# A change to a kernel

A Trainium2 kernel in raw Bass for eight cores. Each change is traced through the code before it is run; then its result is given, and at the end why.

## The inputs

The reference program's inputs, by name, type and shape, before any split over the cores:

~~~text
L0_attn_x: float32 [2, 4096, 4096]
L0_attn_Wq: float32 [4096, 4096]
L0_attn_Wk: float32 [128, 4096]
L0_attn_Wv: float32 [128, 4096]
L0_attn_Wo: float32 [4096, 4096]
L0_ffn_base_W: float32 [4096, 4096]
L0_ffn_router_W: float32 [8, 4096]
L0_ffn_lora_A: float32 [8, 4096, 16]
L0_ffn_lora_B: float32 [8, 16, 4096]
~~~

## The kernel

This version passes the check below. Parts that the changes do not touch are left out, as marked.

~~~python
import contextlib
import numpy as np
import concourse.bass as bass
import concourse.mybir as mybir
from concourse.bass_utils import run_bass_kernel_spmd
F32 = mybir.dt.float32
BF16 = mybir.dt.bfloat16
AF = mybir.ActivationFunctionType
ALU = mybir.AluOpType
D = 4096
DH = 128
H = 32
TOWN = 1024
TEXT = 1536
NT = 8
NTX = 12
OC = 512
NSLAB = D // OC
EPS = 1e-5
SCALE = 1.0 / float(np.sqrt(DH))
NCORES = 8
XO = [2, 3, 4, 5, 6, 7, 8, 9, 0, 1, 10, 11]
NQF = 4
UNITS = ([(h, 0) for h in range(NQF)] + [(h, 1) for h in range(NQF)]
         + [(h, f) for h in range(NQF, H) for f in range(2)])
UNIT_AT = {u: n for n, u in enumerate(UNITS)}
NSTEP = 64
GAPS = [5, 5, 3, 5, 4, 2, 4, 3]
LAST_FILL = -(-(len(UNITS) - 2 * NQF) * 32 // sum(GAPS))
GAPS_END = [2, 2, 1, 1, 1, 1, 1, 1]
D_EARLY = 30
BK = [6, 7, 0, 1, 2, 3, 4, 5]
def _rope_cache(S=4096, Dh=DH, base=10000.0):
    inv_freq = 1.0 / base ** (np.arange(0, Dh, 2, dtype=np.float32) / Dh)
    t = np.arange(S, dtype=np.float32)
    f = np.outer(t, inv_freq)
    cos = np.zeros((S, Dh), dtype=np.float32)
    sin = np.zeros((S, Dh), dtype=np.float32)
    cos[:, 0::2] = np.cos(f); cos[:, 1::2] = np.cos(f)
    sin[:, 0::2] = np.sin(f); sin[:, 1::2] = np.sin(f)
    return cos, sin
def _rope_places():
    out = [([], [], []) for _ in range(NSTEP)]
    done, u = 0, 2 * NQF
    for i in range(LAST_FILL):
        for k, n in enumerate(GAPS):
            done += n
            while u < len(UNITS) and done >= 32 * (u - 2 * NQF + 1):
                out[i][0 if k < 2 else 1 if k < 7 else 2].append(u)
                u += 1
    assert u == len(UNITS)
    return out
def build_program():
    nc = bass.Bass("TRN2", target_bir_lowering=False)
    def din(name, shape, dt=F32):
        return nc.dram_tensor(name, list(shape), dt, kind="ExternalInput").ap()
# ... lines 57 to 60 left out
    wo_p = din("wo_p", (32 * 128, D))
    base_p = din("base_p", (32 * 128, D))
    ra_p = din("ra_p", (128, 32 * 136))
    b_all = din("b_all", (128, D))
    cos_o = din("cos_o", (128, TOWN))
    sin_o = din("sin_o", (128, TOWN))
    cos_h = din("cos_h", (128, 512))
    sin_h = din("sin_h", (128, 512))
    kbias = din("kbias", (128, 24))
    alphas = din("alphas", (128, 16))
    identity = din("identity", (128, 128))
    out_hbm = nc.dram_tensor("out", [TOWN, D], F32, kind="ExternalOutput").ap()
    x1_dram = nc.dram_tensor("x1_scratch", [TOWN, D], BF16, kind="Internal").ap()
    R1 = 16384 + 64
    R2 = R1 + 65536
    W0 = R2 + 65536
    X0 = W0 + 4 * 8192
    CONST = X0 + 47168
    def sb(name, shape, dt, off):
        return nc.alloc_sbuf_tensor_at(name, list(shape), dt, offset=off)
    ln1T = sb("ln1T", (128, 32, TOWN), BF16, R1)
    y = sb("y", (128, NT, D), BF16, R1)
    xst = [sb(f"xst{i}", (128, D), F32, R2 + 16384 * i) for i in range(2)]
    xt = [sb(f"xt{i}", (128, D), BF16, R2 + 32768 + 8192 * i) for i in range(2)]
    lnh = [sb(f"lnh{i}", (128, 32, 128), BF16, R2 + 49152 + 8192 * i) for i in range(2)]
    attn_T = sb("attn_T", (128, 32, TOWN), BF16, R2)
    ln2T = sb("ln2T", (128, 32, TOWN), BF16, R2)
    woff = [W0 + 8192 * i for i in range(4)] + [X0, X0 + 8192]
    wq_s = [sb(f"wq{i}", (128, 32, 128), BF16, woff[i]) for i in range(4)]
    wp_s = [sb(f"wp{i}", (128, 8, OC), BF16, woff[i]) for i in range(6)]
    wk_s = sb("wk_s", (128, 32, 128), BF16, X0)
    wv_s = sb("wv_s", (128, 32, 128), BF16, X0 + 8192)
    sig = [sb(f"sig{i}", (128, 6, 512), BF16, X0 + 6144 * i) for i in range(2)]
    bl = [sb(f"bl{i}", (128, 2, 2, 128), BF16, X0 + 12288 + 1024 * i) for i in range(2)]
    at1 = [sb(f"at1_{i}", (128, 128), F32, X0 + 14336 + 512 * i) for i in range(2)]
    at2 = [sb(f"at2_{i}", (128, 128), F32, X0 + 15360 + 512 * i) for i in range(2)]
    q_s = [sb(f"q{i}", (128, 2, TOWN), BF16, X0 + 16384 + 4096 * i) for i in range(3)]
    cosh_s = sb("cosh_s", (128, 512), F32, X0 + 16384 + 8192)
    sinh_s = sb("sinh_s", (128, 512), F32, X0 + 16384 + 10240)
    kT = sb("kT", (128, TEXT), BF16, X0 + 28672)
    v1 = sb("v1", (128, NTX, 130), BF16, X0 + 31744)
    coso_s = sb("coso_s", (128, TOWN), F32, X0 + 34880)
    sino_s = sb("sino_s", (128, TOWN), F32, X0 + 38976)
    rt1 = sb("rt1", (128, 512), F32, X0 + 43072)
    rt2 = sb("rt2", (128, 512), F32, X0 + 45120)
    ra_s = sb("ra_s", (128, 32, 136), BF16, X0 + 16384)
    xre = [sb(f"xre{i}", (128, D), BF16, X0 + 25088 + 8192 * i) for i in range(2)]
    brd = [sb(f"brd{i}", (128, OC), BF16, X0 + 41472 + 1024 * i) for i in range(2)]
    midgT = sb("midgT", (128, NT, 128), BF16, X0 + 43520)
    midg = [sb(f"midg{i}", (128, 128), BF16, X0 + 45568 + 256 * i) for i in range(2)]
    bny_a = sb("bny_a", (128, 4, 8, 6), F32, X0 + 46080)
    OST = [X0 + 4096 * i for i in range(4)] + [X0 + 16384, X0 + 20480]
    ost = [sb(f"ost{i}", (128, 1024), F32, OST[i]) for i in range(6)]
    identB = sb("identB", (128, 128), BF16, CONST)
    kbias_s = sb("kbias_s", (128, 24), F32, CONST + 256)
    alpha_s = sb("alpha_s", (128, 4, 2, 2), F32, CONST + 352)
    eps_s = sb("eps_s", (128, 1), F32, CONST + 416)
    bnf = [sb(f"bnf{i}", (128, 8, 6), F32, CONST + 448 + 192 * i) for i in range(2)]
    bny_b = sb("bny_b", (128, 4, 8, 6), F32, CONST + 832)
    small = sb("small", (128, 78), F32, CONST + 1600)
    mv = [small[:, 2 * i:2 * i + 2] for i in range(4)]
    lnv = [small[:, 8 + i:9 + i] for i in range(4)]
    rstd = [small[:, 12 + i:13 + i] for i in range(4)]
    nmr = [small[:, 16 + i:17 + i] for i in range(4)]
    rc4 = small[:, 20:24].rearrange("p (a b) -> p a b", a=2)
    u4 = [small[:, 24 + 4 * i:28 + 4 * i].rearrange("p (a b) -> p a b", a=2) for i in range(2)]
    u12 = [small[:, 32 + 2 * i:34 + 2 * i] for i in range(2)]
    m8 = small[:, 36:44]
# ... lines 129 to 135 left out
    ps_all = es.enter_context(nc.psum_tensor("ps_all", [128, 4096], F32))
    ps = [ps_all[:, 512 * i:512 * (i + 1)] for i in range(8)]
    psb = [p.bitcast(BF16) for p in ps]
    def bny(t):
        return bny_a[:, t, :, :] if t < 4 else bny_b[:, t - 4, :, :]
    sem = lambda name: nc.alloc_semaphore(name=name)
    s_ident = sem("s_ident")
    s_cst = sem("s_cst")
    s_rope = sem("s_rope")
    s_one = sem("s_one")
    s_x = [[sem(f"s_x{b}{p}") for p in range(2)] for b in range(2)]
    s_wkv = sem("s_wkv")
    s_w = [sem(f"s_w{i}") for i in range(6)]
    s_ra = sem("s_ra")
    s_brd = [sem("s_brd0"), sem("s_brd1")]
    s_xre = [sem("s_xre0"), sem("s_xre1")]
    s_x1w = [sem("s_x1w0"), sem("s_x1w1")]
    s_x1r = [sem("s_x1r0"), sem("s_x1r1")]
    s_out = [sem(f"s_out{i}") for i in range(6)]
    s_ch = sem("s_ch")
    s_var = sem("s_var")
    s_lnl = sem("s_lnl")
    s_rs = sem("s_rs")
    s_nm = sem("s_nm")
    s_apv = sem("s_apv")
    s_aps = sem("s_aps")
    s_t1 = sem("s_t1")
    s_t1e = sem("s_t1e")
    s_kv = sem("s_kv")
    s_kfree = sem("s_kfree")
    s_kr = sem("s_kr")
    s_ve = sem("s_ve")
    s_q = sem("s_q")
    s_qf = sem("s_qf")
# ... lines 170 to 177 left out
    s_pev = sem("s_pev")
    s_wf = sem("s_wf")
    s_v1 = sem("s_v1")
    s_r1 = sem("s_r1")
    s_n1 = sem("s_n1")
    s_ap1 = sem("s_ap1")
    s_add = sem("s_add")
    s_v2 = sem("s_v2")
    s_r2 = sem("s_r2")
    s_ap2 = sem("s_ap2")
    s_t2 = sem("s_t2")
    s_t2e = sem("s_t2e")
    s_rt = sem("s_rt")
    s_dl = sem("s_dl")
    s_ex = sem("s_ex")
    s_mg = sem("s_mg")
    s_mt = sem("s_mt")
    s_mte = sem("s_mte")
    s_ymm = sem("s_ymm")
    s_yev = sem("s_yev")
    s_vf = sem("s_vf")
    s_rf = sem("s_rf")
    s_nf = sem("s_nf")
    s_apf = sem("s_apf")
    s_fadd = sem("s_fadd")
    def x_at(k):
        return 16 * (k // 2 + 1)
    def w_head(h):
        return 16 * (h // 4 + 1)
    def w_piece(p):
        return 16 * ((8 if p % 6 < 4 else 0) + p // 6 + 1)
    def last_unit(h):
        return UNIT_AT[(h, 1)]
    def ln_of(d, k):
        if k < 8:
            return ln1T[:, d, k * 128:(k + 1) * 128]
        return lnh[k & 1][:, d, :]
    def sync_body(e):
        def x_tile(k):
            if k >= 2:
                e.wait_ge(s_apv, k - 1)
                e.wait_ge(s_aps, k - 1)
            for p in range(2):
                e.dma_start(out=xst[k & 1][:, 2048 * p:2048 * (p + 1)],
                            in_=x_ext[XO[k] * 128:(XO[k] + 1) * 128, 2048 * p:2048 * (p + 1)]
                            ).then_inc(s_x[k & 1][p], 16)
# ... lines 224 to 232 left out
        for k in range(3, NTX):
            x_tile(k)
        for t in range(NT):
            e.wait_ge(s_add, t + 1)
            e.dma_start(out=x1_dram[t * 128:(t + 1) * 128, :], in_=y[:, t, :]).then_inc(s_x1w[t & 1], 16)
        for t in range(2):
            if t == 0:
                e.wait_ge(s_x1w[0], 64)
                e.wait_ge(s_x1w[1], 64)
            e.dma_start(out=xre[t][:, :], in_=x1_dram[t * 128:(t + 1) * 128, :]).then_inc(s_x1r[t], 16)
        for t in range(NT):
            for p in range(4):
                n = 4 * t + p
                e.wait_ge(s_fadd, n + 1)
                e.dma_start(out=out_hbm[t * 128:(t + 1) * 128, 1024 * p:1024 * (p + 1)],
                            in_=ost[n % 6][:, :]).then_inc(s_out[n % 6], 16)
            if t + 2 < NT:
                e.dma_start(out=xre[t & 1][:, :], in_=x1_dram[(t + 2) * 128:(t + 3) * 128, :]
                            ).then_inc(s_x1r[t & 1], 16)
        for i in range(6):
            e.wait_ge(s_out[i], 16 * ((32 - i + 5) // 6))
        e.nop()
    def gpsimd_body(e):
        def head(h):
            e.dma_start(out=wq_s[h % 4].rearrange("p a b -> p (a b)"),
                        in_=wq_p[h * 128:(h + 1) * 128, :]).then_inc(s_w[h % 4], 16)
        def piece(p):
            src = wo_p if p < 32 else base_p
            r = (p % 32) * 128
            if p >= 6:
                s, k = (p - 6) // 4, (p - 6) % 4
                if k < 3:
                    e.wait_ge(s_wf, 3 * s + k + 1)
                elif s < 8:
                    e.wait_ge(s_pmm, 8 * (s + 1))
                else:
                    e.wait_ge(s_ymm, 8 * (s - 7))
            e.dma_start(out=wp_s[p % 6].rearrange("p a b -> p (a b)"),
                        in_=src[r:r + 128, :]).then_inc(s_w[p % 6], 16)
        def rider(s):
            if s >= 2:
                e.wait_ge(s_ymm, 8 * (s - 1))
            e.dma_start(out=brd[s & 1][:, :], in_=b_all[:, s * OC:(s + 1) * OC]).then_inc(s_brd[s & 1], 16)
        def residual(t):
            if t >= 2:
                e.wait_ge(s_add, t - 1)
            e.dma_start(out=xre[t & 1][:, :], in_=x_ext[(t + 2) * 128:(t + 3) * 128, :]
                        ).then_inc(s_xre[t & 1], 16)
        e.dma_start(out=identB[:, :], in_=identity[:, :]).then_inc(s_ident, 16)
        e.wait_ge(s_x[0][1], x_at(0))
        e.dma_start(out=wk_s.rearrange("p a b -> p (a b)"), in_=wk_p[:, :]).then_inc(s_wkv, 16)
        e.dma_start(out=wv_s.rearrange("p a b -> p (a b)"), in_=wv_p[:, :]).then_inc(s_wkv, 16)
        for h in range(NQF):
            e.wait_ge(s_x[h & 1][1], x_at(h + 2))
            head(h)
        for h in range(4, H):
            e.wait_ge(s_q, last_unit(h - 4) + 1)
            head(h)
        for p in range(4):
            e.wait_ge(s_q, last_unit(28 + p) + 1)
            piece(p)
        e.wait_ge(s_at, NSTEP)
        piece(4)
        piece(5)
        e.dma_start(out=ra_s.rearrange("p a b -> p (a b)"), in_=ra_p[:, :]).then_inc(s_ra, 16)
        rider(0)
        rider(1)
        residual(0)
        residual(1)
        for p in range(6, 34):
            piece(p)
        for t in range(2, 5):
            residual(t)
        for p in range(34, 38):
            piece(p)
        for t in range(5, NT):
            residual(t)
        for p in range(38, 64):
            piece(p)
            s = (p - 38) // 4 + 2
            if (p - 38) % 4 == 3 and s < NSLAB:
                rider(s)
    def tensor_body(e):
        def q_units(units):
            for h, f in units:
                u = UNIT_AT[(h, f)]
                bank = ps[6 + (u & 1)]
                if u >= 2:
                    e.wait_ge(s_qf, u - 1)
                if f == 0:
                    e.wait_ge(s_w[h % 4], w_head(h))
                if u in (0, NQF):
                    e.wait_ge(s_t1e, 16 * (f + 1))
                for d in range(32):
                    m = e.matmul(bank[:, :], wq_s[h % 4][:, d, :], ln1T[:, d, 512 * f:512 * (f + 1)],
                                 start=(d == 0), stop=(d == 31))
                    if d == 31:
                        m.then_inc(s_q)
                    yield
        def fill(gen, n):
            for _ in range(n):
                next(gen, None)
# ... lines 335 to 376 left out
        def scores(i, j):
            hp, c = i // 4, i % 4
            n = 6 * i + j
            if j == 0 and c == 0:
                e.wait_ge(s_qr, last_unit(2 * hp + 1) + 1)
            if n >= 3:
                e.wait_ge(s_sig, n - 2)
            e.matmul(ps[n % 3].rearrange("p (h q) -> p h q", h=2),
                     kT[:, 256 * c + 128 * j:256 * c + 128 * j + 128],
                     q_s[hp % 3][:, :, 256 * c:256 * c + 256], start=True, stop=True).then_inc(s_sc)
        def av(i, h):
            c = i % 4
# ... lines 389 to 401 left out
        def at_transposes(i):
            e.wait_ge(s_bl, 4 * (i + 1))
            if i >= 1:
                e.wait_ge(s_ate, i)
            for h in range(2):
                for qh in range(2):
                    n = 2 * h + qh
                    m = e.transpose(psb[5][:, n * 128:(n + 1) * 128], bl[i & 1][:, h, qh, :], identB[:, :])
            m.then_inc(s_at)
        def o_mm(s, t, d):
            p = 4 * s + d // 8
            if t == 0 and d % 8 == 0:
                e.wait_ge(s_w[p % 6], w_piece(p))
            if d == 0 and s > 0:
                e.wait_ge(s_pev, 8 * (s - 1) + t + 1)
            m = e.matmul(ps[BK[t]][:, :], attn_T[:, d, t * 128:(t + 1) * 128], wp_s[p % 6][:, d % 8, :],
                         start=(d == 0), stop=(d == 31))
            if d == 31:
                m.then_inc(s_pmm)
            elif t == 7 and d % 8 == 7:
                m.then_inc(s_wf)
        def o_early(t):
            if t < 2:
                e.wait_ge(s_qf, len(UNITS))
            for d in range(D_EARLY):
                if d == 0 or d == 28:
                    e.wait_ge(s_ate, 56 if d == 0 else 60)
                o_mm(0, t, d)
                yield
        def o_first_two():
            yield from o_early(0)
            yield from o_early(1)
# ... lines 434 to 485 left out
        def t2_fill(r, f):
            i = 4 * r + f
            if f == 0:
                e.wait_ge(s_ap2, r + 1)
            e.wait_ge(s_pev, 56 + (i & 1) + 1) if i < 2 else e.wait_ge(s_t2e, i - 1)
            for j in range(8):
                d = 8 * f + j
                m = e.transpose(psb[6 + (i & 1)][:, j * 128:(j + 1) * 128], y[:, r, d * 128:(d + 1) * 128],
                                identB[:, :])
            m.then_inc(s_t2)
        def router(r):
            e.wait_ge(s_t2e, 4 * (r + 1))
            if r == 0:
                e.wait_ge(s_ra, 16)
                e.wait_ge(s_pev, 56 + 3)
            else:
                e.wait_ge(s_mg, r)
            for d in range(32):
                m = e.matmul(ps[0][:, 0:136], ln2T[:, d, r * 128:(r + 1) * 128], ra_s[:, d, :],
                             start=(d == 0), stop=(d == 31))
            m.then_inc(s_rt)
        def mid_transpose(r):
            e.wait_ge(s_mg, r + 1)
            e.wait_ge(s_pev, 56 + 4) if r == 0 else e.wait_ge(s_mte, r)
            e.transpose(psb[1][:, 0:128], midg[r & 1][:, :], identB[:, :]).then_inc(s_mt)
        def b_bank(s, t):
            return ps[2 + t % 4] if s == 0 else ps[BK[t]]
        def b_mm(s, t, d):
            p = 32 + 4 * s + d // 8
            if t == 0 and d % 8 == 0:
                e.wait_ge(s_w[p % 6], w_piece(p))
            if d == 0:
                if s == 0:
                    e.wait_ge(s_pev, 56 + 5 + t) if t < 4 else e.wait_ge(s_yev, t - 3)
                elif s == 1:
                    e.wait_ge(s_yev, 8)
                else:
                    e.wait_ge(s_yev, 8 * (s - 1) + t + 1)
            m = e.matmul(b_bank(s, t)[:, :], ln2T[:, d, t * 128:(t + 1) * 128], wp_s[p % 6][:, d % 8, :],
                         start=(d == 0), stop=False)
            if t == 7 and d % 8 == 7 and d < 31:
                m.then_inc(s_wf)
        def b_rider(s, t):
            if t == 0:
                e.wait_ge(s_brd[s & 1], 16 * (s // 2 + 1))
            if s == 0:
                e.wait_ge(s_mte, t + 1)
            e.matmul(b_bank(s, t)[:, :], midgT[:, t, :], brd[s & 1][:, :],
                     start=False, stop=True).then_inc(s_ymm)
        for t in range(NT):
            for d in range(32):
                o_mm(NSLAB - 1, t, d)
            if t == 4:
                for f in range(4):
# ... lines 540 to 547 left out
        for t in range(NT):
            r = t + 2
            for d in range(8):
                b_mm(0, t, d)
            if r < NT:
                t2_fill(r, 0)
                t2_fill(r, 1)
            for d in range(8, 16):
                b_mm(0, t, d)
            if r < NT:
                t2_fill(r, 2)
            for d in range(16, 24):
                b_mm(0, t, d)
            if r < NT:
                t2_fill(r, 3)
            for d in range(24, 32):
                b_mm(0, t, d)
            if r < NT:
                router(r)
            if t + 1 < NT:
                mid_transpose(t + 1)
            b_rider(0, t)
        for s in range(1, NSLAB - 1):
            for k in range(4):
                for t in range(NT):
                    for d in range(8 * k, 8 * k + 8):
                        b_mm(s, t, d)
                    if k == 3:
                        b_rider(s, t)
        for t in range(NT):
            for d in range(32):
                b_mm(NSLAB - 1, t, d)
            b_rider(NSLAB - 1, t)
    def vector_body(e):
        ch = 0
        def step(inst):
            nonlocal ch
            inst.then_inc(s_ch)
            ch += 1
        def k_rope(k):
            kb = ps[2 + (k & 1)]
            own = k < 8
            c0 = (k if own else k - 8) * 128
            cs, sn = (coso_s, sino_s) if own else (cosh_s, sinh_s)
            e.wait_ge(s_kv, k + 1)
            if k == 0:
                e.wait_ge(s_rope, 64)
            e.tensor_mul(rt1[:, 0:128], kb[:, 0:128], cs[:, c0:c0 + 128])
# ... lines 596 to 600 left out
        def q_rope(u):
            h, f = UNITS[u]
            bank = ps[6 + (u & 1)]
            c0 = 512 * f
            hp = h // 2
            if hp >= 3:
                e.wait_ge(s_sc, 6 * (4 * (hp - 3) + 4))
            e.wait_ge(s_q, u + 1)
            e.tensor_mul(rt1[:, :], bank[:, :], coso_s[:, c0:c0 + 512])
            e.tensor_mul(rt2[0:64, :], bank[64:128, :], sino_s[64:128, c0:c0 + 512])
            e.tensor_mul(rt2[64:128, :], bank[0:64, :], sino_s[0:64, c0:c0 + 512]).then_inc(s_qf)
            e.wait_ge(s_qf, u + 1)
            e.tensor_add(q_s[hp % 3][:, h & 1, c0:c0 + 512], rt1[:, :], rt2[:, :]).then_inc(s_qr)
# ... lines 614 to 618 left out
        for k in range(NTX + 2):
            if k < NTX:
                p, b = k & 1, xst[k & 1]
                for j in range(8):
                    if j % 4 == 0:
                        e.wait_ge(s_x[p][j // 4], x_at(k))
                    m = e.bn_stats(bnf[p][:, j, :], b[:, j * 512:(j + 1) * 512])
                step(m)
                e.wait_ge(s_ch, ch)
                e.bn_aggr(mv[p][:, :], bnf[p][:, :, :]).then_inc(s_var)
            if k >= 2:
                k_rope(k - 2)
            if k < NTX:
                e.wait_ge(s_rs, k + 1)
                e.tensor_scalar(nmr[p][:, :], mv[p][:, 0:1], rstd[p][:, :], -1.0,
                                ALU.mult, ALU.mult).then_inc(s_nm)
                if k >= 2:
                    e.wait_ge(s_t1, 4 * (k - 1))
                e.tensor_scalar(xt[p][:, 0:2048], b[:, 0:2048], mv[p][:, 0:1], rstd[p][:, :],
                                ALU.subtract, ALU.mult).then_inc(s_apv)
            if 5 <= k:
# ... lines 640 to 646 left out
        def blend(i, h):
# ... lines 648 to 650 left out
            e.wait_ge(s_av, n + 1)
            step(e.reciprocal(rc4[:, :, :], sums))
            e.wait_ge(s_ch, ch)
            step(e.tensor_mul(u4[w][:, :, :], rc4[:, :, :], alpha_s[:, c, :, :]))
            e.wait_ge(s_ch, ch)
            step(e.tensor_add(u12[w][:, :], u4[w][:, :, 0], u4[w][:, :, 1]))
            for qh in range(2):
                step(e.tensor_scalar(at1[qh][:, :], ps[3 + qh][:, 0:128], u4[w][:, qh, 0:1], None, ALU.mult))
            for qh in range(2):
                e.wait_ge(s_ch, ch - 1 + qh)
                step(e.scalar_tensor_tensor(at2[qh][:, :], ps[3 + qh][:, 129:257], u12[w][:, qh:qh + 1],
                                            at1[qh][:, :], ALU.mult, ALU.add))
            if h == 0 and i >= 2:
                e.wait_ge(s_at, i - 1)
            for qh in range(2):
                e.wait_ge(s_ch, ch - 1 + qh)
                e.scalar_tensor_tensor(bl[i & 1][:, h, qh, :], ps[3 + qh][:, 258:386], u4[w][:, qh, 1:2],
                                       at2[qh][:, :], ALU.mult, ALU.add).then_inc(s_bl)
        e.wait_ge(s_cst, 32)
# ... lines 670 to 678 left out
        def y_stats(s, t):
            e.wait_ge(s_pev, 8 * s + t + 1)
            step(e.bn_stats(bny(t)[:, s, :], y[:, t, s * OC:(s + 1) * OC]))
        for s in range(NSLAB - 1):
            for t in range(NT):
                y_stats(s, t)
        def choose(r):
            lg = ps[0][:, 128:136]
            e.wait_ge(s_rt, r + 1)
            step(e.max(m8[:, :], lg))
            e.wait_ge(s_ch, ch)
            e.tensor_scalar(dlg[:, :], lg, m8[:, 0:1], None, ALU.subtract).then_inc(s_dl)
            e.wait_ge(s_ex, r + 1)
            step(e.scalar_tensor_tensor(gate[:, :], lg, m8[:, 1:2], edl[:, :], ALU.is_ge, ALU.mult))
            e.wait_ge(s_ch, ch)
            step(e.reduce_sum(gsum[:, :], gate[:, :], mybir.AxisListType.X))
            e.wait_ge(s_ch, ch)
            step(e.reciprocal(rgs[:, :], gsum[:, :]))
            e.wait_ge(s_ch, ch)
            step(e.tensor_scalar(w8[:, :], gate[:, :], rgs[:, :], 2.0, ALU.mult, ALU.mult))
            e.wait_ge(s_ch, ch)
            if r >= 2:
                e.wait_ge(s_mt, r - 1)
            e.tensor_mul(midg[r & 1].rearrange("p (a b) -> p a b", a=8),
                         ps[0][:, 0:128].rearrange("p (a b) -> p a b", a=8),
                         w8[:, :].unsqueeze(2).broadcast_to([128, 8, 16])).then_inc(s_mg)
        for t in range(NT + 1):
            p = t & 1
            if t < NT:
                y_stats(NSLAB - 1, t)
                e.wait_ge(s_ch, ch)
                e.bn_aggr(mv[p][:, :], bny(t)).then_inc(s_v1)
            if t >= 1:
                u = t - 1
# ... lines 713 to 715 left out
            if t < NT:
                e.wait_ge(s_r1, t + 1)
                e.tensor_scalar(nmr[p][:, :], mv[p][:, 0:1], rstd[p][:, :], -1.0,
                                ALU.mult, ALU.mult).then_inc(s_n1)
            if t >= 1:
                e.wait_ge(s_add, u + 1)
                for j in range(8):
                    m = e.bn_stats(bnf[u & 1][:, j, :], y[:, u, j * 512:(j + 1) * 512])
                step(m)
                e.wait_ge(s_ch, ch)
                e.bn_aggr(mv[2 + (u & 1)][:, :], bnf[u & 1][:, :, :]).then_inc(s_v2)
                e.wait_ge(s_r2, u + 1)
                e.wait_ge(s_x1w[u & 1], 16 * (u // 2 + 1))
                e.tensor_scalar(y[:, u, :], y[:, u, :], mv[2 + (u & 1)][:, 0:1], rstd[2 + (u & 1)][:, :],
                                ALU.subtract, ALU.mult).then_inc(s_ap2)
            if t >= 3:
                choose(t - 3)
        choose(6)
        choose(7)
        def z_stats(s, t):
            e.wait_ge(s_yev, 8 * s + t + 1)
            step(e.bn_stats(bny(t)[:, s, :], y[:, t, s * OC:(s + 1) * OC]))
        for s in range(NSLAB - 1):
            for t in range(NT):
                z_stats(s, t)
        def last_add(t, p):
            n = 4 * t + p
            e.wait_ge(s_apf, n + 1)
            if p == 0:
                e.wait_ge(s_x1r[t & 1], 16 * (t // 2 + 1))
            o = ost[n % 6]
            e.tensor_add(o[:, :], o[:, :], xre[t & 1][:, 1024 * p:1024 * (p + 1)]).then_inc(s_fadd)
        for t in range(NT + 1):
            p = t & 1
            if t < NT:
                z_stats(NSLAB - 1, t)
                e.wait_ge(s_ch, ch)
                e.bn_aggr(mv[p][:, :], bny(t)).then_inc(s_vf)
            if t >= 1:
                last_add(t - 1, 0)
            if t < NT:
                e.wait_ge(s_rf, t + 1)
                e.tensor_scalar(nmr[p][:, :], mv[p][:, 0:1], rstd[p][:, :], -1.0,
                                ALU.mult, ALU.mult).then_inc(s_nf)
            if t >= 1:
                for q in range(1, 4):
                    last_add(t - 1, q)
    def scalar_body(e):
        nln = 0
        def rstd_of(i):
            nonlocal nln
            e.activation(out=lnv[i][:, :], in_=mv[i][:, 1:2], func=AF.Ln, bias=eps_s[:, :]).then_inc(s_lnl)
            nln += 1
            e.wait_ge(s_lnl, nln)
            return e.activation(out=rstd[i][:, :], in_=lnv[i][:, :], func=AF.Exp, scale=-0.5)
        e.wait_ge(s_one, 1)
        for k in range(NTX + 1):
            if k < NTX:
# ... lines 774 to 777 left out
                if k >= 2:
                    e.wait_ge(s_t1, 4 * (k - 1))
                e.activation(out=xt[p][:, 2048:4096], in_=xst[p][:, 2048:4096], func=AF.Identity,
                             scale=rstd[p][:, :], bias=nmr[p][:, :]).then_inc(s_aps)
                for f in range(4):
                    i = 4 * k + f
                    dst = (ln1T[:, 8 * f:8 * f + 8, k * 128:(k + 1) * 128] if k < 8
                           else lnh[k & 1][:, 8 * f:8 * f + 8, :])
                    if k >= 10 and f == 0:
                        e.wait_ge(s_kv, k - 1)
                    e.wait_ge(s_t1, i + 1)
                    e.activation(out=dst, in_=psb[i & 1].rearrange("p (a b) -> p a b", a=8),
                                 func=AF.Copy).then_inc(s_t1e)
            if k >= 1:
                e.wait_ge(s_kv, k)
                e.activation(out=v1[:, XO[k - 1], 1:129], in_=ps[4 + ((k - 1) & 1)][:, 0:128],
                             func=AF.Copy).then_inc(s_ve)
        def sigmoid(i, j):
            n = 6 * i + j
            c = i % 4
            if j == 0 and i >= 2:
                e.wait_ge(s_av, 2 * (i - 1))
            e.wait_ge(s_sc, n + 1)
            e.activation(out=sig[i & 1][:, j, :], in_=ps[n % 3], func=AF.Sigmoid, scale=SCALE,
                         bias=kbias_s[:, c * 6 + j:c * 6 + j + 1]).then_inc(s_sig)
        def at_evict(i):
            hp, c = i // 4, i % 4
            e.wait_ge(s_at, i + 1)
            e.activation(out=attn_T[:, 2 * hp:2 * hp + 2, 256 * c:256 * c + 256],
                         in_=psb[5][:, 0:512].rearrange("p (h q) -> p h q", h=2),
                         func=AF.Copy).then_inc(s_ate)
        e.wait_ge(s_cst, 32)
        for j in range(6):
# ... lines 811 to 821 left out
        def o_evict(s, t):
            e.wait_ge(s_pmm, 8 * s + t + 1)
            e.activation(out=y[:, t, s * OC:(s + 1) * OC], in_=ps[BK[t]], func=AF.Copy).then_inc(s_pev)
        def norm1(t):
            p = t & 1
            e.wait_ge(s_v1, t + 1)
            rstd_of(p).then_inc(s_r1)
            e.wait_ge(s_n1, t + 1)
            e.activation(out=y[:, t, :], in_=y[:, t, :], func=AF.Identity, scale=rstd[p][:, :],
                         bias=nmr[p][:, :]).then_inc(s_ap1)
        def norm2(t):
            e.wait_ge(s_v2, t + 1)
            rstd_of(2 + (t & 1)).then_inc(s_r2)
        def t2_evict(r):
            for f in range(4):
                i = 4 * r + f
                e.wait_ge(s_t2, i + 1)
                e.activation(out=ln2T[:, 8 * f:8 * f + 8, r * 128:(r + 1) * 128],
                             in_=psb[6 + (i & 1)].rearrange("p (a b) -> p a b", a=8),
                             func=AF.Copy).then_inc(s_t2e)
        def expo(r):
            e.wait_ge(s_dl, r + 1)
            e.activation(out=edl[:, :], in_=dlg[:, :], func=AF.Exp).then_inc(s_ex)
        def mid_evict(r):
            e.wait_ge(s_mt, r + 1)
            e.activation(out=midgT[:, r, :], in_=psb[1][:, 0:128], func=AF.Copy).then_inc(s_mte)
        def z_evict(s, t):
            bank = ps[2 + t % 4] if s == 0 else ps[BK[t]]
            e.wait_ge(s_ymm, 8 * s + t + 1)
            e.activation(out=y[:, t, s * OC:(s + 1) * OC], in_=bank, func=AF.Copy).then_inc(s_yev)
        for s in range(NSLAB - 1):
            for t in range(NT):
                o_evict(s, t)
        L = NSLAB - 1
        o_evict(L, 0)
        norm1(0)
        o_evict(L, 1)
        o_evict(L, 2)
        norm1(1)
        o_evict(L, 3)
        norm2(0)
        o_evict(L, 4)
        norm1(2)
        t2_evict(0)
        o_evict(L, 5)
# ... lines 867 to 873 left out
        for i in range(4, NT + 1):
# ... lines 875 to 877 left out
            if i >= 5:
                z_evict(0, i - 5)
            t2_evict(i - 2)
            norm2(i - 1)
            expo(i - 3)
        mid_evict(5)
        z_evict(0, 4)
        t2_evict(7)
        expo(6)
        mid_evict(6)
        z_evict(0, 5)
        expo(7)
        mid_evict(7)
        z_evict(0, 6)
        z_evict(0, 7)
        for s in range(1, NSLAB - 1):
            for t in range(NT):
                z_evict(s, t)
        for t in range(NT):
            p = t & 1
            z_evict(NSLAB - 1, t)
            e.wait_ge(s_vf, t + 1)
            rstd_of(p).then_inc(s_rf)
            e.wait_ge(s_nf, t + 1)
            for q in range(4):
                n = 4 * t + q
                if n >= 6:
                    e.wait_ge(s_out[n % 6], 16 * (n // 6))
                e.activation(out=ost[n % 6][:, :], in_=y[:, t, 1024 * q:1024 * (q + 1)], func=AF.Identity,
                             scale=rstd[p][:, :], bias=nmr[p][:, :]).then_inc(s_apf)
    block = nc.Block()
    with block:
        block.sync(sync_body)
        block.gpsimd(gpsimd_body)
        block.tensor(tensor_body)
        block.vector(vector_body)
        block.scalar(scalar_body)
    es.close()
    return nc
def _pieces(wT):
    return np.ascontiguousarray(wT.reshape(4, 8, 128, 8, 512).transpose(3, 0, 2, 1, 4).reshape(32 * 128, D))
def _host_inputs(inputs):
    x = np.asarray(inputs["L0_attn_x"])
    Wq = np.asarray(inputs["L0_attn_Wq"]); Wk = np.asarray(inputs["L0_attn_Wk"])
    Wv = np.asarray(inputs["L0_attn_Wv"]); Wo = np.asarray(inputs["L0_attn_Wo"])
    baseW = np.asarray(inputs["L0_ffn_base_W"]); routerW = np.asarray(inputs["L0_ffn_router_W"])
    loraA = np.asarray(inputs["L0_ffn_lora_A"]); loraB = np.asarray(inputs["L0_ffn_lora_B"])
    wq_p = np.ascontiguousarray(Wq.reshape(H, 128, 32, 128).transpose(0, 3, 2, 1).reshape(H * 128, D))
    wk_p = np.ascontiguousarray(Wk.reshape(128, 32, 128).transpose(2, 1, 0).reshape(128, D))
    wv_p = np.ascontiguousarray(Wv.reshape(128, 32, 128).transpose(2, 1, 0).reshape(128, D))
    wo_p = _pieces(Wo.T)
    base_p = _pieces(baseW.T)
    ra = np.concatenate([loraA.transpose(1, 0, 2).reshape(D, 128), routerW.T], axis=1)
    ra_p = np.ascontiguousarray(ra.reshape(32, 128, 136).transpose(1, 0, 2).reshape(128, 32 * 136))
    b_all = np.ascontiguousarray(loraB.reshape(128, D))
    cos, sin = _rope_cache()
    sinx = np.concatenate([sin[:, 64:], -sin[:, :64]], axis=1)
    identity = np.eye(128, dtype=np.float32)
    lin = np.linspace(0.0, 1.0, 256, dtype=np.float32)
    in_maps = []
    for core in range(NCORES):
        b, q = core // 4, core % 4
        t0 = 1024 * q
        lo = max(0, t0 - 256); hi = min(4096, t0 + 1280)
        rows = slice(lo - (t0 - 256), hi - (t0 - 256))
        x_ext_a = np.zeros((TEXT, D), dtype=np.float32)
        x_ext_a[rows] = x[b, lo:hi]
        cosk = np.zeros((TEXT, DH), dtype=np.float32)
        sink = np.zeros((TEXT, DH), dtype=np.float32)
        cosk[rows] = cos[lo:hi]
        sink[rows] = sinx[lo:hi]
        own = slice(256, 1280)
        halo = np.r_[0:256, 1280:1536]
        kbias_a = np.zeros((128, 24), dtype=np.float32)
        if q == 3:
            kbias_a[:, 3 * 6 + 4] = -30000.0
            kbias_a[:, 3 * 6 + 5] = -30000.0
        alpha_a = np.zeros((128, 4, 2, 2), dtype=np.float32)
        for c in range(4):
            a = lin.copy()
            if q == 0 and c == 0:
                a = np.ones(256, dtype=np.float32)
            for qh in range(2):
                alpha_a[:, c, qh, 0] = 1.0 - a[qh * 128:(qh + 1) * 128]
                alpha_a[:, c, qh, 1] = a[qh * 128:(qh + 1) * 128]
        in_maps.append({
            "x_ext": x_ext_a, "wq_p": wq_p, "wk_p": wk_p, "wv_p": wv_p, "wo_p": wo_p,
            "base_p": base_p, "ra_p": ra_p, "b_all": b_all,
            "cos_o": np.ascontiguousarray(cosk[own].T), "sin_o": np.ascontiguousarray(sink[own].T),
            "cos_h": np.ascontiguousarray(cosk[halo].T), "sin_h": np.ascontiguousarray(sink[halo].T),
            "kbias": kbias_a, "alphas": alpha_a.reshape(128, 16), "identity": identity,
        })
    return in_maps
def kernel(**inputs):
    in_maps = _host_inputs(inputs)
    nc = build_program()
    res = run_bass_kernel_spmd(nc, in_maps, core_ids=list(range(NCORES)))
    out = np.empty((2, 4096, D), dtype=np.float32)
    for core in range(NCORES):
        b, q = core // 4, core % 4
        out[b, 1024 * q:1024 * (q + 1)] = res.results[core]["out"]
    return out
~~~

## The check

Each version is built for the chip and then run in the instruction-level simulator with its race detector on. The run must end, and the outputs must be finite and agree with the reference within bounds. A version can fail by a data race, a semaphore race, a deadlock, NaN or inf, wrong values, a read of memory that it has not written, or a refusal by the build. The simulator fills memory that was never written with NaN and refuses most reads of bytes that still belong to an earlier tile.

## Change 1, to the kernel above

~~~diff
--- before.py
+++ after.py
@@ -29,6 +29,8 @@
 LAST_FILL = -(-(len(UNITS) - 2 * NQF) * 32 // sum(GAPS))
 GAPS_END = [2, 2, 1, 1, 1, 1, 1, 1]
 D_EARLY = 30
+NFULL = 6
+ZC = 3328
 BK = [6, 7, 0, 1, 2, 3, 4, 5]
 def _rope_cache(S=4096, Dh=DH, base=10000.0):
     inv_freq = 1.0 / base ** (np.arange(0, Dh, 2, dtype=np.float32) / Dh)
@@ -80,6 +82,7 @@
         return nc.alloc_sbuf_tensor_at(name, list(shape), dt, offset=off)
     ln1T = sb("ln1T", (128, 32, TOWN), BF16, R1)
     y = sb("y", (128, NT, D), BF16, R1)
+    zt = sb("zt", (128, NT, ZC), BF16, R1)
     xst = [sb(f"xst{i}", (128, D), F32, R2 + 16384 * i) for i in range(2)]
     xt = [sb(f"xt{i}", (128, D), BF16, R2 + 32768 + 8192 * i) for i in range(2)]
     lnh = [sb(f"lnh{i}", (128, 32, 128), BF16, R2 + 49152 + 8192 * i) for i in range(2)]
@@ -88,6 +91,7 @@
     woff = [W0 + 8192 * i for i in range(4)] + [X0, X0 + 8192]
     wq_s = [sb(f"wq{i}", (128, 32, 128), BF16, woff[i]) for i in range(4)]
     wp_s = [sb(f"wp{i}", (128, 8, OC), BF16, woff[i]) for i in range(6)]
+    wh_s = [w.rearrange("p a b -> p (a b)").rearrange("p (a b) -> p a b", a=16) for w in wp_s]
     wk_s = sb("wk_s", (128, 32, 128), BF16, X0)
     wv_s = sb("wv_s", (128, 32, 128), BF16, X0 + 8192)
     sig = [sb(f"sig{i}", (128, 6, 512), BF16, X0 + 6144 * i) for i in range(2)]
@@ -109,8 +113,10 @@
     midgT = sb("midgT", (128, NT, 128), BF16, X0 + 43520)
     midg = [sb(f"midg{i}", (128, 128), BF16, X0 + 45568 + 256 * i) for i in range(2)]
     bny_a = sb("bny_a", (128, 4, 8, 6), F32, X0 + 46080)
-    OST = [X0 + 4096 * i for i in range(4)] + [X0 + 16384, X0 + 20480]
-    ost = [sb(f"ost{i}", (128, 1024), F32, OST[i]) for i in range(6)]
+    OST = [R1 + 53248 + 4096 * i for i in range(3)] + [X0 + 16384, X0 + 20480]
+    ost = [sb(f"ost{i}", (128, 1024), F32, OST[i]) for i in range(5)]
+    BNZ = [X0 + 46080 + 256 * i for i in range(4)] + [CONST + 832 + 256 * i for i in range(3)] + [X0 + 24576]
+    bnz = [sb(f"bnz{i}", (128, 9, 6), F32, BNZ[i]) for i in range(8)]
     identB = sb("identB", (128, 128), BF16, CONST)
     kbias_s = sb("kbias_s", (128, 24), F32, CONST + 256)
     alpha_s = sb("alpha_s", (128, 4, 2, 2), F32, CONST + 352)
@@ -151,7 +157,7 @@
     s_xre = [sem("s_xre0"), sem("s_xre1")]
     s_x1w = [sem("s_x1w0"), sem("s_x1w1")]
     s_x1r = [sem("s_x1r0"), sem("s_x1r1")]
-    s_out = [sem(f"s_out{i}") for i in range(6)]
+    s_out = [sem(f"s_out{i}") for i in range(5)]
     s_ch = sem("s_ch")
     s_var = sem("s_var")
     s_lnl = sem("s_lnl")
@@ -195,6 +201,9 @@
     s_mte = sem("s_mte")
     s_ymm = sem("s_ymm")
     s_yev = sem("s_yev")
+    s_ta = sem("s_ta")
+    s_tb = sem("s_tb")
+    s_tfree = sem("s_tfree")
     s_vf = sem("s_vf")
     s_rf = sem("s_rf")
     s_nf = sem("s_nf")
@@ -245,12 +254,12 @@
                 n = 4 * t + p
                 e.wait_ge(s_fadd, n + 1)
                 e.dma_start(out=out_hbm[t * 128:(t + 1) * 128, 1024 * p:1024 * (p + 1)],
-                            in_=ost[n % 6][:, :]).then_inc(s_out[n % 6], 16)
+                            in_=ost[n % 5][:, :]).then_inc(s_out[n % 5], 16)
             if t + 2 < NT:
                 e.dma_start(out=xre[t & 1][:, :], in_=x1_dram[(t + 2) * 128:(t + 3) * 128, :]
                             ).then_inc(s_x1r[t & 1], 16)
-        for i in range(6):
-            e.wait_ge(s_out[i], 16 * ((32 - i + 5) // 6))
+        for i in range(5):
+            e.wait_ge(s_out[i], 16 * ((32 - i + 4) // 5))
         e.nop()
     def gpsimd_body(e):
         def head(h):
@@ -261,7 +270,9 @@
             r = (p % 32) * 128
             if p >= 6:
                 s, k = (p - 6) // 4, (p - 6) % 4
-                if k < 3:
+                if p == 63:
+                    e.wait_ge(s_ymm, 8 * (NFULL + 1))
+                elif k < 3:
                     e.wait_ge(s_wf, 3 * s + k + 1)
                 elif s < 8:
                     e.wait_ge(s_pmm, 8 * (s + 1))
@@ -567,17 +578,50 @@
             if t + 1 < NT:
                 mid_transpose(t + 1)
             b_rider(0, t)
-        for s in range(1, NSLAB - 1):
+        for s in range(1, NFULL):
             for k in range(4):
                 for t in range(NT):
                     for d in range(8 * k, 8 * k + 8):
                         b_mm(s, t, d)
                     if k == 3:
                         b_rider(s, t)
+        for k in range(2):
+            p = 56 + k
+            for t in range(NT):
+                if t == 0:
+                    e.wait_ge(s_w[p % 6], w_piece(p))
+                if k == 0:
+                    e.wait_ge(s_yev, 8 * (NFULL - 1) + t + 1)
+                for d in range(16):
+                    m = e.matmul(ps[BK[t]][:, 0:256], ln2T[:, 16 * k + d, t * 128:(t + 1) * 128],
+                                 wh_s[p % 6][:, d, :], start=(k == 0 and d == 0), stop=False)
+                if k == 0 and t == 7:
+                    m.then_inc(s_wf)
+                if k == 1:
+                    if t == 0:
+                        e.wait_ge(s_brd[0], 16 * 4)
+                    e.matmul(ps[BK[t]][:, 0:256], midgT[:, t, :], brd[0][:, 0:256],
+                             start=False, stop=True).then_inc(s_ymm)
         for t in range(NT):
+            ba, bb = ps[BK[2 * (t % 4)]], ps[BK[2 * (t % 4) + 1]]
+            e.wait_ge(s_yev, 8 * NFULL + 2 * t + 2) if t < 4 else e.wait_ge(s_tfree, t - 3)
             for d in range(32):
-                b_mm(NSLAB - 1, t, d)
-            b_rider(NSLAB - 1, t)
+                p = 58 + d // 8
+                if t == 0 and d % 8 == 0:
+                    e.wait_ge(s_w[p % 6], w_piece(p))
+                e.matmul(ba[:, :], ln2T[:, d, t * 128:(t + 1) * 128], wp_s[p % 6][:, d % 8, :],
+                         start=(d == 0), stop=False)
+            if t == 0:
+                e.wait_ge(s_brd[1], 16 * 4)
+            e.matmul(ba[:, :], midgT[:, t, :], brd[1][:, :], start=False, stop=True).then_inc(s_ta)
+            for d in range(32):
+                p = 62 + d // 16
+                if t == 0 and d % 16 == 0:
+                    e.wait_ge(s_w[p % 6], w_piece(p))
+                e.matmul(bb[:, 0:256], ln2T[:, d, t * 128:(t + 1) * 128], wh_s[p % 6][:, d % 16, :],
+                         start=(d == 0), stop=False)
+            e.matmul(bb[:, 0:256], midgT[:, t, :], brd[0][:, 256:512],
+                     start=False, stop=True).then_inc(s_tb)
     def vector_body(e):
         ch = 0
         def step(inst):
@@ -734,23 +778,28 @@
         choose(7)
         def z_stats(s, t):
             e.wait_ge(s_yev, 8 * s + t + 1)
-            step(e.bn_stats(bny(t)[:, s, :], y[:, t, s * OC:(s + 1) * OC]))
-        for s in range(NSLAB - 1):
+            step(e.bn_stats(bnz[t][:, s, :], zt[:, t, s * OC:min((s + 1) * OC, ZC)]))
+        for s in range(NFULL + 1):
             for t in range(NT):
                 z_stats(s, t)
         def last_add(t, p):
             n = 4 * t + p
             e.wait_ge(s_apf, n + 1)
+            if p == 3:
+                e.wait_ge(s_tfree, t + 1)
             if p == 0:
                 e.wait_ge(s_x1r[t & 1], 16 * (t // 2 + 1))
-            o = ost[n % 6]
+            o = ost[n % 5]
             e.tensor_add(o[:, :], o[:, :], xre[t & 1][:, 1024 * p:1024 * (p + 1)]).then_inc(s_fadd)
         for t in range(NT + 1):
             p = t & 1
             if t < NT:
-                z_stats(NSLAB - 1, t)
+                e.wait_ge(s_ta, t + 1)
+                e.bn_stats(bnz[t][:, 7, :], ps[BK[2 * (t % 4)]][:, :])
+                e.wait_ge(s_tb, t + 1)
+                step(e.bn_stats(bnz[t][:, 8, :], ps[BK[2 * (t % 4) + 1]][:, 0:256]))
                 e.wait_ge(s_ch, ch)
-                e.bn_aggr(mv[p][:, :], bny(t)).then_inc(s_vf)
+                e.bn_aggr(mv[p][:, :], bnz[t][:, :, :]).then_inc(s_vf)
             if t >= 1:
                 last_add(t - 1, 0)
             if t < NT:
@@ -848,7 +897,8 @@
         def z_evict(s, t):
             bank = ps[2 + t % 4] if s == 0 else ps[BK[t]]
             e.wait_ge(s_ymm, 8 * s + t + 1)
-            e.activation(out=y[:, t, s * OC:(s + 1) * OC], in_=bank, func=AF.Copy).then_inc(s_yev)
+            c1 = min((s + 1) * OC, ZC)
+            e.activation(out=zt[:, t, s * OC:c1], in_=bank[:, 0:c1 - s * OC], func=AF.Copy).then_inc(s_yev)
         for s in range(NSLAB - 1):
             for t in range(NT):
                 o_evict(s, t)
@@ -890,21 +940,29 @@
         mid_evict(7)
         z_evict(0, 6)
         z_evict(0, 7)
-        for s in range(1, NSLAB - 1):
+        for s in range(1, NFULL + 1):
             for t in range(NT):
                 z_evict(s, t)
         for t in range(NT):
             p = t & 1
-            z_evict(NSLAB - 1, t)
             e.wait_ge(s_vf, t + 1)
             rstd_of(p).then_inc(s_rf)
             e.wait_ge(s_nf, t + 1)
             for q in range(4):
                 n = 4 * t + q
-                if n >= 6:
-                    e.wait_ge(s_out[n % 6], 16 * (n // 6))
-                e.activation(out=ost[n % 6][:, :], in_=y[:, t, 1024 * q:1024 * (q + 1)], func=AF.Identity,
-                             scale=rstd[p][:, :], bias=nmr[p][:, :]).then_inc(s_apf)
+                o = ost[n % 5]
+                if n >= 5:
+                    e.wait_ge(s_out[n % 5], 16 * (n // 5))
+                if q < 3:
+                    e.activation(out=o[:, :], in_=zt[:, t, 1024 * q:1024 * (q + 1)], func=AF.Identity,
+                                 scale=rstd[p][:, :], bias=nmr[p][:, :]).then_inc(s_apf)
+                else:
+                    e.activation(out=o[:, 0:256], in_=zt[:, t, 3072:ZC], func=AF.Identity,
+                                 scale=rstd[p][:, :], bias=nmr[p][:, :])
+                    e.activation(out=o[:, 256:768], in_=ps[BK[2 * (t % 4)]], func=AF.Identity,
+                                 scale=rstd[p][:, :], bias=nmr[p][:, :]).then_inc(s_apf)
+                    e.activation(out=o[:, 768:1024], in_=ps[BK[2 * (t % 4) + 1]][:, 0:256], func=AF.Identity,
+                                 scale=rstd[p][:, :], bias=nmr[p][:, :]).then_inc(s_tfree)
     block = nc.Block()
     with block:
         block.sync(sync_body)
@@ -914,8 +972,11 @@
         block.scalar(scalar_body)
     es.close()
     return nc
-def _pieces(wT):
-    return np.ascontiguousarray(wT.reshape(4, 8, 128, 8, 512).transpose(3, 0, 2, 1, 4).reshape(32 * 128, D))
+def _pieces(wT, rows=8):
+    c = D // rows
+    n = wT.shape[1] // c
+    w = wT.reshape(32 // rows, rows, 128, n, c).transpose(3, 0, 2, 1, 4)
+    return np.ascontiguousarray(w.reshape(n * 32 // rows * 128, D))
 def _host_inputs(inputs):
     x = np.asarray(inputs["L0_attn_x"])
     Wq = np.asarray(inputs["L0_attn_Wq"]); Wk = np.asarray(inputs["L0_attn_Wk"])
@@ -926,10 +987,12 @@
     wk_p = np.ascontiguousarray(Wk.reshape(128, 32, 128).transpose(2, 1, 0).reshape(128, D))
     wv_p = np.ascontiguousarray(Wv.reshape(128, 32, 128).transpose(2, 1, 0).reshape(128, D))
     wo_p = _pieces(Wo.T)
-    base_p = _pieces(baseW.T)
+    base_p = np.concatenate([_pieces(baseW[:3072].T), _pieces(baseW[3072:ZC].T, 16),
+                             _pieces(baseW[ZC:3840].T), _pieces(baseW[3840:].T, 16)])
     ra = np.concatenate([loraA.transpose(1, 0, 2).reshape(D, 128), routerW.T], axis=1)
     ra_p = np.ascontiguousarray(ra.reshape(32, 128, 136).transpose(1, 0, 2).reshape(128, 32 * 136))
-    b_all = np.ascontiguousarray(loraB.reshape(128, D))
+    b_all = loraB.reshape(128, D)
+    b_all = np.ascontiguousarray(np.concatenate([b_all[:, :ZC], b_all[:, 3840:], b_all[:, ZC:3840]], axis=1))
     cos, sin = _rope_cache()
     sinx = np.concatenate([sin[:, 64:], -sin[:, :64]], axis=1)
     identity = np.eye(128, dtype=np.float32)
~~~

### Trace

1. Hunks in order.
 - Constants `NFULL = 6`, `ZC = 3328`.
 - `zt` (128, 8, 3328) BF16 at `R1`, over `y`; `wh_s`, a 16x256 view of `wp_s`.
 - `ost` goes from 6 slots to 5, three at `R1+53248`, two at `X0+16384`; new `bnz` (9x6); `s_out` has 5 entries; new `s_ta`, `s_tb`, `s_tfree`.
 - sync_body: modulus 5. gpsimd_body: `piece(63)` waits on `s_ymm`.
 - tensor_body: slabs 0..5 as before, then a 256-column slab (pieces 56, 57), then 768 columns per tile left in PSUM (pieces 58..63).
 - vector_body: statistics from `zt` and from PSUM. scalar_body: `z_evict` into `zt`, output read from `zt` and PSUM.
 - Host: `_pieces` with a row count, reordered `base_p` and `b_all`.

2. Bytes. `zt` takes 8*3328*2 = 53248, so `ost[0..2]` fill R1+53248..65536, exactly the old end of `y`. `ost[3]` is X0+16384..20480 and `ost[4]` X0+20480..24576. `bnz[7]` is X0+24576..24792, below `xre[0]` at X0+25088. `bnz[0..3]` end at X0+46080+768+216 = X0+47064, under 47168. `bnz[4..6]` end at CONST+832+512+216 = CONST+1560, under `small` at CONST+1600. No two live buffers overlap among these.

3. Does `z_evict(0, t)` into `zt` destroy rows of `y` still to be transposed? The strides are 6656 and 8192 bytes. t=0 writes 0..1024 (y tile 0); t=1 writes 6656..7680 (tile 0); t=5 writes 33280..34304 (tile 4); t=7 writes 46592..47616 (tile 5). The touched tile never exceeds t. `e.wait_ge(s_ymm, 8 * s + t + 1)` follows `b_rider(0, t)`, which the PE issues after `t2_fill(t)`; the Trainium skill states that matmuls complete in program order. `t2_fill` waits on `s_ap2`, whose DVE instruction waited on `s_x1w` for the store of that tile. From slab 1 on, `s_ymm >= 9` is behind every `t2_fill`. The same chain covers `ost[0..2]`, which lie in y tiles 6 and 7.

4. Is `ra_s` still live under `bnz[7]` and `ost[3..4]`? `z_stats(0, 7)` waits for `s_yev >= 8`, which follows `b_rider(0, 7)`, after `router(7)`. `ost` is written later still. `bny` under `bnz[0..2]` and `bnz[4..6]` is used by DVE only, and its last `bn_aggr` increments `s_v1`, which ACT waits for before the `s_r1` increment that DVE waits for ahead of every `bnz` write.

5. Weight slots. `piece(p)` overwrites piece p-6.
 - p=56: s=12, k=2, `s_wf >= 39`; p=57: `s_ymm >= 40`. Both belong to the end of B slab 4 (pieces 50, 51).
 - p=58, 59, 60: `s_wf` 40, 41, 42, B slab 5; p=61: `s_ymm >= 48`.
 - p=62 overwrites piece 56: s=14, k=0, `s_wf >= 43`. The count is 24 from O slabs, 18 from B slabs 0..5, then one at `if k == 0 and t == 7`, on the last matmul that reads piece 56. It reaches 43.
 - p=63 overwrites piece 57: `s_ymm >= 56`; 48 plus the eight riders of k=1 makes 56.
 `w_piece(62)` = 16*(8+10+1) = 304, and slot 2 has eight heads plus pieces 2, 8, ..., 62, eleven, so 19 loads.

6. Can the gpsimd queue block the PE? The order is 57, rider(6), 58..61, rider(7), 62, 63. rider(6) needs `s_ymm >= 40`; 58..61 and rider(7) need slab 5, whose pieces 52..55 and rider(5) were queued earlier. 62 needs k=0 of the narrow slab (piece 56), and 63 needs k=1 (piece 57, rider 6). Each lies behind what it needs. The rider waits `16 * 4` match riders 0, 2, 4, 6 and 1, 3, 5, 7.

7. Values. `base_p` is 24+2+4+2 = 32 pieces. With rows=16, c=256, n=1, the reshape (2,16,128,1,256) transposed gives (1,2,128,16,256), so the free index is row*256+col, which `wh_s` reads, with depth 16k+d. `b_all` columns 3072:3328 keep their place, 3328:3584 hold 3840:4096, and 3584:4096 hold 3328:3840. Thus `brd[0][:, 0:256]`, `brd[0][:, 256:512]` and `brd[1]` match the three column groups, and the output places 256, 512 and 256 columns in that order.

8. PSUM reuse. The narrow slab starts on bank BK[t] after `s_yev >= 40+t+1`, slab 5's eviction. Final tile t<4 takes BK[2t], BK[2t+1] after `s_yev >= 48+2t+2`, both evictions of slab 6. Tile 4 waits `s_tfree >= 1`, tile 7 waits 4. `s_tfree` is on ACT's last read of the pair; the skill says ScalarE's queue is strict FIFO, so the `ba` read precedes it. DVE's `bn_stats` reads precede `s_vf`, which ACT waited for. Does any pair share a bank at once? DVE reads `ba` after `s_ta` while the PE writes `bb`, another bank; during ACT's reads of tile t, DVE's next PSUM pair is t+1, disjoint modulo 4. Each bank holds one accumulation group, opened with `start=(d == 0)`, in the narrow slab with `start=(k == 0 and d == 0)`, so no bits are cleared under another.

9. Statistics. Seven slices of `zt` (six of 512, one of 256), then 512 and 256 from PSUM, fill all nine rows of `bnz[t]` before `bn_aggr`; the `s_ch` wait follows the last `bn_stats`. 3072+256+512+256 = 4096. The groups have unequal sizes; the Trainium skill does not say how `bn_aggr` weights them. Six values per record for each group leave room for counts, but that point rests on the instruction rather than a printed line.

10. Output ring. `n >= 5` waits `s_out[n % 5] >= 16 * (n // 5)`: n=5 waits 16, n=31 waits 96 on slot 1. Final totals (32-i+4)//5 give 7, 7, 6, 6, 6, sum 32. For q=3, `s_apf` fires on the second activation, before the third writes `o[:, 768:1024]`. Does the add read early? `if p == 3: e.wait_ge(s_tfree, t + 1)` answers it.

11. Could five slots lock DVE and ACT? ACT's tile t-1 at q=3 is n=4t-1 and needs slot of 4t-6, tile t-2 q=2. DVE does `last_add(t-2, 2)` in iteration t-1, before iteration t waits on `s_rf >= t+1`. Iteration t's statistics need PE tile t, which needs `s_tfree >= t-3`, already given. q=0 needs tile t-3 q=3, earlier still. The cycle does not form. `nmr[p]` is rewritten only after `s_rf >= t+1`, behind all ACT reads of tile t-2.

12. Unseen parts of scalar_body (lines 867-877) order early evictions; the printed waits carry the argument above without them. Operands are legal by kind: ACT and DVE read fp32 PSUM, matmul outputs stay in one bank.

13. Weighing: no place left open leads to a failure. The riskiest new access is `z_evict` writing `zt` over `y` at a different stride, closed by `e.wait_ge(s_ymm, 8 * s + t + 1)` together with 6656t falling in tile t or lower. A residual doubt is the unequal `bn_aggr` groups. The forecast is a pass.

Verdict before the run: it passes the check (chance of passing: 88 in 100).

### Result

The version passed the check. It also gave the right result on a Trainium2 chip.

## Why change 1 passed

A near version read memory that it had not written, or went out of bounds:

~~~text
RuntimeError: Attempt to read data for sbuf tensor wh2_66 (id: 29) accessed memory that's potentially conflicting with
  - wp2_60 (line 82, 
~~~

From that version to this one:

~~~diff
--- before.py
+++ after.py
@@ -92,5 +92,5 @@
     wq_s = [sb(f"wq{i}", (128, 32, 128), BF16, woff[i]) for i in range(4)]
     wp_s = [sb(f"wp{i}", (128, 8, OC), BF16, woff[i]) for i in range(6)]
-    wh_s = [sb(f"wh{i}", (128, 16, OC // 2), BF16, woff[i]) for i in range(6)]
+    wh_s = [w.rearrange("p a b -> p (a b)").rearrange("p (a b) -> p a b", a=16) for w in wp_s]
     wk_s = sb("wk_s", (128, 32, 128), BF16, X0)
     wv_s = sb("wv_s", (128, 32, 128), BF16, X0 + 8192)
~~~

The place most easily broken is the 16x256 reading of the weight slots. `piece` loads every slot through `wp_s[p % 6]`, while the narrow matmuls read `wh_s[p % 6][:, d, :]`. Here `wh_s` is built with `w.rearrange(...) for w in wp_s`, so it is the same tensor under another shape: the DMA and the matmul share one owner of the bytes.

In the near version `wh_s` was a separate `sb(f"wh{i}", ...)` at `woff[i]`. Nothing ever wrote under that name. The message names `wh2_66` as the tensor read and `wp2_60` as the conflicting one. Slot 2 fits the first narrow piece, since 56 % 6 = 2, so the refused read is likely the first narrow matmul, `p = 56 + k` with k = 0. The rule comes from the message and the check: most reads of bytes that still belong to another tensor are refused, this one among them, even at the right address.

The other overlays are safe by that rule. `zt`, `ost` and `bnz` are each written under their own name before they are read. Since the separate tensor covered the same 8192 bytes in the same order, the near fault is likely the checker's alone; no chip run of it is shown.

The trace in hindsight. The forecast was right. The pass rests on steps 3 to 11, whose ordering and counts hold when recounted: `s_wf` reaches 24 + 18 + 1 = 43, `s_ymm` 48 + 8 = 56, and the output ring 7 + 7 + 6 + 6 + 6 = 32. 

The trace was incomplete at the near version's risk. Step 1 noted "a 16x256 view of `wp_s`" and step 7 checked its layout, but no step asked under which tensor name those bytes were written; step 13 ranked `zt` over `y` as the riskiest access. The result settles step 9's doubt about unequal `bn_aggr` groups, within the check's bounds and on the chip. Step 12 touched left-out lines without relying on them.

To carry over. When a change reads an existing SBUF buffer in a new shape, check that the new name is a view of the tensor the DMA writes and not a second allocation at the same offset, most reads of which this simulator refuses while the bytes were last written under the other name.
